# FFN block: router logits accumulate in the idle hT PSUM banks with one sigmoid per group read from PSUM; layer-norm statistics and normalisation rescheduled; PE warm-up matmuls added

A Trainium2 kernel in raw Bass, reviewed for correctness before it was run.

## The reference

~~~python
import numpy as np
import jax
import jax.numpy as jnp
def _softmax(x, axis=-1):
    return jax.nn.softmax(x, axis=axis)
def _gelu(x):
    return jax.nn.gelu(x, approximate=True)
def _silu(x):
    return jax.nn.silu(x)
def _sigmoid(x):
    return jax.nn.sigmoid(x)
def _layernorm(x, axis=-1, eps=1e-05):
    m = jnp.mean(x, axis=axis, keepdims=True)
    v = jnp.var(x, axis=axis, keepdims=True)
    return (x - m) / jnp.sqrt(v + eps)
def _scatter_add(tgt, idx, src, axis=0):
    return tgt.at[idx].add(src)
def _segment_sum(src, seg, n):
    return jax.ops.segment_sum(src, seg, n)
kernel_name = 'mk_macaron_d1_jaxref_r4_f7536b'
def setup_inputs(seed: int=0):
    np.random.seed(seed)
    _w = jnp.asarray
    def _L0_attn_setup():
        import jax, jax.numpy as jnp
        import numpy as np
        D_MODEL = 256
        D_STATE = 64
        D_HEAD = 64
        N_HEADS = 16
        D_INNER = D_HEAD * N_HEADS
        K = 4
        BATCH = 4
        SEQ = 1024
        LN_EPS = 1e-05
        def _ssd_scan(xh, Bm, Cm, A_param):
            A_disc = jnp.exp(-jnp.exp(A_param))
            def step(h, inp):
                x_t, B_t, C_t = inp
                h = h * A_disc + B_t[:, None, None, :] * x_t[..., None]
                y_t = jnp.einsum('bhdn,bn->bhd', h, C_t)
                return (h, y_t)
            b = xh.shape[0]
            h0 = jnp.zeros((b, N_HEADS, D_HEAD, D_STATE), xh.dtype)
            xs = (jnp.swapaxes(xh, 0, 1), jnp.swapaxes(Bm, 0, 1), jnp.swapaxes(Cm, 0, 1))
            _, ys = jax.lax.scan(step, h0, xs)
            return jnp.swapaxes(ys, 0, 1)
        key = jax.random.key(seed)
        k0, k1, k2, k3, k4 = jax.random.split(key, 5)
        x = jax.random.normal(k0, (BATCH, SEQ, D_MODEL), jnp.float32)
        in_proj_w = jax.random.normal(k1, (2 * D_INNER + 2 * D_STATE, D_MODEL), jnp.float32) / np.sqrt(D_MODEL).astype(np.float32)
        conv_w = jax.random.normal(k2, (D_INNER, 1, K), jnp.float32) * 0.5
        conv_b = jax.random.normal(k3, (D_INNER,), jnp.float32) * 0.1
        A_param = jnp.broadcast_to(-jnp.log(jnp.arange(1, D_STATE + 1, dtype=jnp.float32))[None, None, :], (N_HEADS, D_HEAD, D_STATE))
        ln_w = jnp.ones((D_INNER,), jnp.float32)
        ln_b = jnp.zeros((D_INNER,), jnp.float32)
        out_proj_w = jax.random.normal(k4, (D_MODEL, D_INNER), jnp.float32) / np.sqrt(D_INNER).astype(np.float32)
        return {'x': x, 'in_proj_w': in_proj_w, 'conv_w': conv_w, 'conv_b': conv_b, 'A_param': A_param, 'ln_w': ln_w, 'ln_b': ln_b, 'out_proj_w': out_proj_w}
    _L0_attn_in = _L0_attn_setup()
    def _L0_ffn_setup():
        import jax, jax.numpy as jnp
        import numpy as np
        B, S, H = (1, 512, 256)
        E, K = (16, 4)
        G, TG = (4, 2)
        I_MOE = 128
        N_SH = 2
        SCALE = 2.5
        def _mlp(x, gw, uw, dw):
            return jax.nn.silu(x @ gw.T) * (x @ uw.T) @ dw.T
        def _route(x2d, router_weight, e_bias):
            T = x2d.shape[0]
            scores = jax.nn.sigmoid(x2d @ router_weight.T)
            sc = scores + e_bias[None, :]
            group_scores = jnp.sum(jax.lax.top_k(sc.reshape(T, G, E // G), 2)[0], axis=-1)
            _, gidx = jax.lax.top_k(group_scores, TG)
            gmask = jnp.zeros((T, G), sc.dtype).at[jnp.arange(T)[:, None], gidx].set(1.0)
            smask = jnp.repeat(gmask, E // G, axis=1)
            masked = jnp.where(smask > 0, sc, 0.0)
            _, tidx = jax.lax.top_k(masked, K)
            tw = jnp.take_along_axis(scores, tidx, axis=1)
            tw = tw / (jnp.sum(tw, axis=-1, keepdims=True) + 1e-20)
            tw = tw * SCALE
            return (tidx, tw)
        def _moe_forward(hidden_states, router_weight, e_bias, gate_w, up_w, down_w, sh_gate_w, sh_up_w, sh_down_w):
            orig_shape = hidden_states.shape
            x = hidden_states.reshape(-1, H)
            T = x.shape[0]
            tidx, tw = _route(x, router_weight, e_bias)
            g = jnp.einsum('th,eih->tei', x, gate_w)
            u = jnp.einsum('th,eih->tei', x, up_w)
            h = jax.nn.silu(g) * u
            yo = jnp.einsum('tei,ehi->teh', h, down_w)
            combine = jnp.zeros((T, E), tw.dtype).at[jnp.arange(T)[:, None], tidx].add(tw)
            routed = jnp.einsum('te,teh->th', combine, yo)
            shared = _mlp(hidden_states.reshape(-1, H), sh_gate_w, sh_up_w, sh_down_w)
            return (routed + shared).reshape(orig_shape)
        key = jax.random.key(seed)
        ks = jax.random.split(key, 9)
        s = 0.02
        return {'hidden_states': jax.random.normal(ks[0], (B, S, H), jnp.float32), 'router_weight': jax.random.normal(ks[1], (E, H), jnp.float32) * s, 'e_bias': jnp.zeros((E,), jnp.float32), 'gate_w': jax.random.normal(ks[2], (E, I_MOE, H), jnp.float32) * s, 'up_w': jax.random.normal(ks[3], (E, I_MOE, H), jnp.float32) * s, 'down_w': jax.random.normal(ks[4], (E, H, I_MOE), jnp.float32) * s, 'sh_gate_w': jax.random.normal(ks[5], (N_SH * I_MOE, H), jnp.float32) * s, 'sh_up_w': jax.random.normal(ks[6], (N_SH * I_MOE, H), jnp.float32) * s, 'sh_down_w': jax.random.normal(ks[7], (H, N_SH * I_MOE), jnp.float32) * s}
    _L0_ffn_in = _L0_ffn_setup()
    _d = {'L0_attn_x': _L0_attn_in['x'], 'L0_attn_in_proj_w': _L0_attn_in['in_proj_w'], 'L0_attn_conv_w': _L0_attn_in['conv_w'], 'L0_attn_conv_b': _L0_attn_in['conv_b'], 'L0_attn_A_param': _L0_attn_in['A_param'], 'L0_attn_ln_w': _L0_attn_in['ln_w'], 'L0_attn_ln_b': _L0_attn_in['ln_b'], 'L0_attn_out_proj_w': _L0_attn_in['out_proj_w'], 'L0_ffn_router_weight': _L0_ffn_in['router_weight'], 'L0_ffn_e_bias': _L0_ffn_in['e_bias'], 'L0_ffn_gate_w': _L0_ffn_in['gate_w'], 'L0_ffn_up_w': _L0_ffn_in['up_w'], 'L0_ffn_down_w': _L0_ffn_in['down_w'], 'L0_ffn_sh_gate_w': _L0_ffn_in['sh_gate_w'], 'L0_ffn_sh_up_w': _L0_ffn_in['sh_up_w'], 'L0_ffn_sh_down_w': _L0_ffn_in['sh_down_w']}
    _x0 = _d['L0_attn_x']
    _d['L0_attn_x'] = jax.random.normal(jax.random.fold_in(jax.random.key(seed), 1), (4, 1024, 256), dtype=_x0.dtype)
    del _x0
    return _d
def reference(L0_attn_x, L0_attn_in_proj_w, L0_attn_conv_w, L0_attn_conv_b, L0_attn_A_param, L0_attn_ln_w, L0_attn_ln_b, L0_attn_out_proj_w, L0_ffn_router_weight, L0_ffn_e_bias, L0_ffn_gate_w, L0_ffn_up_w, L0_ffn_down_w, L0_ffn_sh_gate_w, L0_ffn_sh_up_w, L0_ffn_sh_down_w):
    def _L0_attn_ref(x, in_proj_w, conv_w, conv_b, A_param, ln_w, ln_b, out_proj_w):
        import jax, jax.numpy as jnp
        import numpy as np
        D_MODEL = 256
        D_STATE = 64
        D_HEAD = 64
        N_HEADS = 16
        D_INNER = D_HEAD * N_HEADS
        K = 4
        BATCH = 4
        SEQ = 1024
        LN_EPS = 1e-05
        def _ssd_scan(xh, Bm, Cm, A_param):
            A_disc = jnp.exp(-jnp.exp(A_param))
            def step(h, inp):
                x_t, B_t, C_t = inp
                h = h * A_disc + B_t[:, None, None, :] * x_t[..., None]
                y_t = jnp.einsum('bhdn,bn->bhd', h, C_t)
                return (h, y_t)
            b = xh.shape[0]
            h0 = jnp.zeros((b, N_HEADS, D_HEAD, D_STATE), xh.dtype)
            xs = (jnp.swapaxes(xh, 0, 1), jnp.swapaxes(Bm, 0, 1), jnp.swapaxes(Cm, 0, 1))
            _, ys = jax.lax.scan(step, h0, xs)
            return jnp.swapaxes(ys, 0, 1)
        b, L, _ = x.shape
        xBC = x @ in_proj_w.T
        xc = xBC[..., :D_INNER]
        z = xBC[..., D_INNER:2 * D_INNER]
        Bm = xBC[..., 2 * D_INNER:2 * D_INNER + D_STATE]
        Cm = xBC[..., 2 * D_INNER + D_STATE:]
        xt = jnp.swapaxes(xc, 1, 2)
        y = jax.lax.conv_general_dilated(xt, conv_w, window_strides=(1,), padding=[(K - 1, 0)], feature_group_count=D_INNER, dimension_numbers=('NCH', 'OIH', 'NCH'))
        xc = jnp.swapaxes(y + conv_b[None, :, None], 1, 2)
        xc = jax.nn.silu(xc)
        xh = xc.reshape(b, L, N_HEADS, D_HEAD)
        yssd = _ssd_scan(xh, Bm, Cm, A_param).reshape(b, L, D_INNER)
        yg = yssd * jax.nn.silu(z)
        mu = yg.mean(-1, keepdims=True)
        var = yg.var(-1, keepdims=True)
        yn = (yg - mu) / jnp.sqrt(var + LN_EPS) * ln_w + ln_b
        return yn @ out_proj_w.T
    def _L0_ffn_ref(hidden_states, router_weight, e_bias, gate_w, up_w, down_w, sh_gate_w, sh_up_w, sh_down_w):
        import jax, jax.numpy as jnp
        import numpy as np
        B, S, H = (1, 512, 256)
        E, K = (16, 4)
        G, TG = (4, 2)
        I_MOE = 128
        N_SH = 2
        SCALE = 2.5
        def _mlp(x, gw, uw, dw):
            return jax.nn.silu(x @ gw.T) * (x @ uw.T) @ dw.T
        def _route(x2d, router_weight, e_bias):
            T = x2d.shape[0]
            scores = jax.nn.sigmoid(x2d @ router_weight.T)
            sc = scores + e_bias[None, :]
            group_scores = jnp.sum(jax.lax.top_k(sc.reshape(T, G, E // G), 2)[0], axis=-1)
            _, gidx = jax.lax.top_k(group_scores, TG)
            gmask = jnp.zeros((T, G), sc.dtype).at[jnp.arange(T)[:, None], gidx].set(1.0)
            smask = jnp.repeat(gmask, E // G, axis=1)
            masked = jnp.where(smask > 0, sc, 0.0)
            _, tidx = jax.lax.top_k(masked, K)
            tw = jnp.take_along_axis(scores, tidx, axis=1)
            tw = tw / (jnp.sum(tw, axis=-1, keepdims=True) + 1e-20)
            tw = tw * SCALE
            return (tidx, tw)
        def _moe_forward(hidden_states, router_weight, e_bias, gate_w, up_w, down_w, sh_gate_w, sh_up_w, sh_down_w):
            orig_shape = hidden_states.shape
            x = hidden_states.reshape(-1, H)
            T = x.shape[0]
            tidx, tw = _route(x, router_weight, e_bias)
            g = jnp.einsum('th,eih->tei', x, gate_w)
            u = jnp.einsum('th,eih->tei', x, up_w)
            h = jax.nn.silu(g) * u
            yo = jnp.einsum('tei,ehi->teh', h, down_w)
            combine = jnp.zeros((T, E), tw.dtype).at[jnp.arange(T)[:, None], tidx].add(tw)
            routed = jnp.einsum('te,teh->th', combine, yo)
            shared = _mlp(hidden_states.reshape(-1, H), sh_gate_w, sh_up_w, sh_down_w)
            return (routed + shared).reshape(orig_shape)
        return _moe_forward(hidden_states, router_weight, e_bias, gate_w, up_w, down_w, sh_gate_w, sh_up_w, sh_down_w)
    x = L0_attn_x
    x = x + 0.5 * _L0_ffn_ref(_layernorm(x, axis=-1), L0_ffn_router_weight, L0_ffn_e_bias, L0_ffn_gate_w, L0_ffn_up_w, L0_ffn_down_w, L0_ffn_sh_gate_w, L0_ffn_sh_up_w, L0_ffn_sh_down_w)
    x = x + _L0_attn_ref(_layernorm(x, axis=-1), L0_attn_in_proj_w, L0_attn_conv_w, L0_attn_conv_b, L0_attn_A_param, L0_attn_ln_w, L0_attn_ln_b, L0_attn_out_proj_w)
    x = x + 0.5 * _L0_ffn_ref(_layernorm(x, axis=-1), L0_ffn_router_weight, L0_ffn_e_bias, L0_ffn_gate_w, L0_ffn_up_w, L0_ffn_down_w, L0_ffn_sh_gate_w, L0_ffn_sh_up_w, L0_ffn_sh_down_w)
    return x
_drawn_inputs = setup_inputs
def setup_inputs(seed=0):
    import zlib
    import numpy as np
    out = dict(_drawn_inputs(seed))
    spreads = {'L0_attn_ln_w': (1.0, 0.2), 'L0_attn_ln_b': (0.0, 0.1), 'L0_ffn_e_bias': (0.0, 0.52)}
    factors = {'L0_ffn_router_weight': 8.0,
     'L0_ffn_gate_w': 4.041,
     'L0_ffn_up_w': 4.003,
     'L0_ffn_down_w': 4.011,
     'L0_ffn_sh_gate_w': 3.55,
     'L0_ffn_sh_up_w': 3.536,
     'L0_ffn_sh_down_w': 3.525}
    for name, (base, spread) in spreads.items():
        noise = np.random.default_rng([zlib.crc32(name.encode()), seed]).standard_normal(out[name].shape)
        drawn = base * np.exp(spread * noise) if base else spread * noise
        out[name] = jnp.asarray(drawn.astype(out[name].dtype))
    for name, factor in factors.items():
        out[name] = (out[name] * factor).astype(out[name].dtype)
    return out
~~~

## The kernel before

This version passed the check below.

Parts that the change does not touch are left out, as marked.

~~~python
from contextlib import ExitStack
import concourse.bass as bass
from concourse import mybir
P = 128
D = 256
KT = D // P
TOK = 4096
TILE = 512
SUB = TILE // P
NT = TOK // TILE
E = 16
SH = 2
NU = SH + E
GROUPS = 4
EPG = E // GROUPS
NB = TOK // P
GT = (2, 4, 2)
NG = len(GT)
TILE0 = [sum(GT[0:g]) for g in range(NG)]
GB = [SUB * n for n in GT]
GMAX = max(GB)
NP = NB // 2
PAIR0 = [2 * t for t in TILE0]
RP = [(4 * n + E) // 4 * 2 for n in GB]
XG_OF = (0, 1, 0)
XQ = 4
YO = 4
GBUF = 4
PIECES_W = [(0, SH), (SH, SH + 6), (SH + 6, SH + 11), (SH + 11, NU)]
NORMALIZE_AT = {("route", 2): 2, ("both", 4): 3, ("both", 6): 4, ("both", 7): 5, ("shared", 8): 6, ("shared", 9): 7}
LATE = (10, 11)
PER = 6
WORDS = [(2 * n + PER - 1) // PER for n in RP]
ROUND = 8388608.0
SENTINEL = -3.0e38
TAKEN = -2.0e38
LN_EPS = 1e-5
DI = 1024
CT = DI // P
NST = 64
HALF = P // 2
TAPS = 4
BATCH = 4
PAIRS = DI // 2
COL_Z, COL_BC, COL_CB = DI, 2 * DI, 2 * DI + P
NCOL = 2 * DI + 2 * P
MAX_RATE = 1.25
# ... lines 48 to 51 left out
ALU = mybir.AluOpType
ACT = mybir.ActivationFunctionType
AX = mybir.AxisListType
# ... lines 55 to 60 left out
def combine_at(g, b):
    return (16 + 2 * b) if g == 0 else (3 + 7 * b // 4)
def ffn_events():
    for r in range(0, 4):
        yield "route", r
    for r in range(4, 8):
        yield "both", r
    for r in range(8, 12):
        yield "route", r
    for r in (8, 9, 0, 1):
        yield "shared", r
    for r in range(12, 16):
        yield "route", r
    for i in range(RP[0]):
        yield "routed", (0, i)
    for r in (2, 3):
        yield "shared", r
    for g in range(1, NG):
        for i in range(RP[g]):
            yield "routed", (g, i)
    for r in (12, 13, 14, 15) + LATE:
        yield "shared", r
UNITS_OF = {"route": 0, "both": SH, "shared": SH, "routed": 1}
EVENTS = list(ffn_events())
OUTPUTS = [(kind, n) for kind, n in EVENTS if kind != "route"]
def ffn_block(nc, ctx, whole, consts, label, src, dst, scratch, w, shared_sems, nth):
    ident, upper, ones_m = consts["ident"], consts["upper"], consts["ones"]
    def sb(name, shape, dt=F32):
        return ctx.enter_context(nc.sbuf_tensor(f"{label}_{name}", shape, dt))
    def psum(name, shape):
        return ctx.enter_context(nc.psum_tensor(f"{label}_{name}", shape, F32))
    def sem(name):
        if name not in shared_sems:
            shared_sems[name] = whole.enter_context(nc.semaphore(f"ffn_{name}"))
        return shared_sems[name]
    def sems(name, n):
        return [sem(f"{name}{i}") for i in range(n)]
    xT_ps = psum("xT_ps", [P, 2, TILE])
    gu_ps = psum("gu_ps", [P, 2, TILE])
    hT_ps = psum("hT_ps", [P, 2, TILE])
    y_ps = psum("y_ps", [P, 2, TILE])
    wgu = sb("wgu", [P, NU, KT, 2 * P])
    wd = sb("wd", [P, NU, D])
    wr = sb("wr", [P, KT, E])
    xn = sb("xn", [P, NB, D])
    xin = sb("xin", [P, NT, SUB, D])
# ... lines 107 to 121 left out
    nbias = sb("nbias", [P, NT, SUB])
    score_of = [sb("score0", [P, GMAX * E]), sb("score1", [P, GMAX * E])]
    sc_of = sb("sc", [P, GMAX * E])
    pmax_of = sb("pmax", [P, GMAX * GROUPS * 2])
# ... lines 126 to 145 left out
    seg = [sb(f"seg{g}", [P, E, GB[g]]) for g in range(2)]
    rows = [sb(f"rows{g}", [P, GB[g], 4], U32) for g in range(NG)]
    w4 = [sb(f"w4_{g}", [P, GB[g], 4]) for g in range(NG)]
    e_of = sb("e_of", [P, 1])
    words = [sb(f"words{g}", [1, WORDS[g]], I32) for g in range(NG)]
    small_in = sem("small_in")
    w_in = sems("w_in", len(PIECES_W))
    init_done = sem("init_done")
    filled = sems("filled", 2)
    x_in = sems("x_in", NT)
    q_in = sems("q_in", XQ)
    var_ready = sem("var_ready")
    rstd_ready = sem("rstd_ready")
    nbias_ready = sem("nbias_ready")
    xn_ready = sem("xn_ready")
    xT_in_psum = sem("xT_in_psum")
    xT_ready = sem("xT_ready")
    logits_in_psum = sem("logits_in_psum")
    logits_copied = sem("logits_copied")
    score_ready = sem("score_ready")
    mask_ready = sem("mask_ready")
    counts_in_psum = sem("counts_in_psum")
    counts_copied = sem("counts_copied")
    rows_ready = sem("rows_ready")
    weights_ready = sem("weights_ready")
    e_ready = sem("e_ready")
    words_in_psum = sem("words_in_psum")
    words_ready = sem("words_ready")
    scattered = sems("scattered", NG)
    gu_ready = sem("gu_ready")
    silu_done = sem("silu_done")
# ... lines 177 to 186 left out
    chain = sem("chain")
    xg = [scratch["xg"][XG_OF[g]] for g in range(NG)]
    yg = scratch["yg"]
    src_v = src.rearrange("(t p s) d -> t p s d", p=P, s=SUB)
    dst_v = dst.rearrange("(t p s) d -> t p s d", p=P, s=SUB)
    xg_v = [a.rearrange("(q p s) d -> q p s d", p=P, s=SUB) for a in xg]
    yg_v = [a.rearrange("(q p s) d -> q p s d", p=P, s=SUB) for a in yg]
    at_event = {e: k for k, e in enumerate(EVENTS)}
    ROUTES = [(k, n) for k, (kind, n) in enumerate(EVENTS) if kind in ("route", "both")]
    COUNT_AT = [("both", 4), ("shared", 0), ("routed", (0, 5))]
    PACK_AT = [("both", 6), ("routed", (0, 1)), ("routed", (0, 9))]
    fresh = nth == 0
    def group_of_pair(r):
        return max(g for g in range(NG) if PAIR0[g] <= r)
    def routed_before(g):
        return sum(RP[0:g])
# ... lines 203 to 206 left out
    def unit_table():
        j = yy = 0
        table = []
        for k, (kind, n) in enumerate(EVENTS):
            for u in range(UNITS_OF[kind]):
                table.append((kind, n, u, yy))
                j += 1
            yy += kind != "route"
        return table
    UNITS = unit_table()
    def routed_units(j):
        return sum(kind == "routed" for kind, _, _, _ in UNITS[0:j])
    def done_at(j):
        if j < 2:
            return None
        kind, n, u, yy = UNITS[j - 2]
        return (kind, n, yy) if u == UNITS_OF[kind] - 1 else None
    block = ctx.enter_context(nc.Block())
    @block.sync
    def _(sp):
# ... lines 227 to 247 left out
        def store_tile(t):
            sp.wait_ge(combined, SUB * (t + 1))
            if 2 * t + 1 in LATE:
                sp.wait_ge(part_out, outputs_before(("both", "shared"), [m for _, m in OUTPUTS].index(2 * t + 1)) + 1)
            sp.dma_start(dst_v[t], xin[:, t]).then_inc(stored, 16)
        sp.dma_start(wr[:], w["router"]).then_inc(small_in, 16)
        sp.dma_start(bias[:], w["e_bias"].partition_broadcast(P)).then_inc(small_in, 16)
        for t in range(NT):
# ... lines 256 to 278 left out
        for i in range(RP[2]):
            store_y(2, i)
            if i % 2 == 0 and XQ + i // 2 < RP[2] // 2:
                load_quad(2, XQ + i // 2)
            for t in range(TILE0[1], TILE0[2]):
# ... lines 284 to 290 left out
    def _(pool):
        G = nc.gpsimd
# ... lines 293 to 301 left out
        pool.wait_ge(init_done, 5 + fresh)
        def rstd_of(t):
            pool.wait_ge(var_ready, t + 1)
            G.tensor_tensor(rstd[:, t], var[:, t], half_neg[:], ALU.pow).then_inc(rstd_ready, 1)
        def scatter(g, b):
            for k in range(4):
                G.indirect_dma_start(xg[g], bass.IndirectOffsetOnAxis(ap=rows[g][:, b, k:k + 1], axis=0),
                                     xn[:, SUB * TILE0[g] + b, :], None, bounds_check=2 * RP[g] * P - 1,
                                     oob_is_err=False).then_inc(scattered[g], 16)
        def scatter_group(g):
            pool.wait_ge(rows_ready, g + 1)
            if fresh and g < 2:
                pool.wait_ge(filled[g], 16 * (RP[g] // 2))
            if XG_OF[g] != g:
                pool.wait_ge(xT_in_psum, at_event["routed", (XG_OF[g], RP[XG_OF[g]] - 1)] + 1)
            for b in range(GB[g]):
                scatter(g, b)
                if g == 0 and b in (1, 2, 4, 6):
                    rstd_of(4 if b == 1 else 4 + b // 2)
        def gather_group(g):
            upto = routed_before(g + 1)
            for s in range(YO):
                pool.wait_ge(yo_stored[s], 16 * len(range(s, upto, YO)))
            for b in range(GB[g]):
                n = SUB * TILE0[g] + b
                if n >= GBUF:
                    pool.wait_ge(combined, n - GBUF + 1)
                for k in range(4):
                    G.indirect_dma_start(gbuf[:, n % GBUF, k, :], None, yg[g],
                                         bass.IndirectOffsetOnAxis(ap=rows[g][:, b, k:k + 1], axis=0),
                                         bounds_check=2 * RP[g] * P - 1,
                                         oob_is_err=False).then_inc(gathered[n % GBUF], 16)
        for t in range(4):
            rstd_of(t)
        scatter_group(0)
        scatter_group(1)
        scatter_group(2)
        gather_group(0)
        gather_group(1)
        gather_group(2)
    @block.scalar
    def _(act):
        A = nc.scalar
        def normalize(t):
            act.wait_ge(x_in[t], 16)
            act.wait_ge(nbias_ready, t + 1)
            for s in range(SUB):
                A.activation(xn[:, t * SUB + s, :], xin[:, t, s, :], ACT.Identity, bias=nbias[:, t, s:s + 1],
                             scale=rstd[:, t, s:s + 1]).then_inc(xn_ready, 1)
        def take_xT(k):
            act.wait_ge(xT_in_psum, k + 1)
            A.copy(xT[:, k % 2], xT_ps[:, k % 2]).then_inc(xT_ready, 1)
        def copy_logits(r, k):
            g = group_of_pair(r)
            act.wait_ge(logits_in_psum, r + 1)
            if g == 2 and r == PAIR0[2]:
                act.wait_ge(weights_ready, 1)
            a = 2 * (r - PAIR0[g]) * E
            A.copy(score_of[g % 2][:, a:a + 2 * E], xT_ps[:, k % 2, 0:2 * E]).then_inc(logits_copied, 1)
        def squash(g):
            act.wait_ge(logits_copied, PAIR0[g] + 2 * GT[g])
            part = score_of[g % 2][:, 0:GB[g] * E]
            A.activation(part, part, ACT.Sigmoid).then_inc(score_ready, 1)
        def silu(j):
            act.wait_ge(gu_ready, j + 1)
            if UNITS[j][0] == "routed":
                A.activation(sg[:, j % 2, :].rearrange("p (s i) -> p s i", s=2),
                             gu_ps[:, j % 2].rearrange("p (s c) -> p s c", s=2)[:, :, 0:P], ACT.Silu).then_inc(silu_done, 1)
            else:
                A.activation(sg[:, j % 2, :], gu_ps[:, j % 2, 0:2 * P], ACT.Silu).then_inc(silu_done, 1)
        def take_y(g, i, yy):
            n = routed_before(g) + i
            act.wait_ge(y_in_psum, yy + 1)
            if n >= YO:
                act.wait_ge(yo_stored[n % YO], 16 * (n // YO))
            A.copy(yo[:, n % YO, :], y_ps[:, yy % 2]).then_inc(y_out, 1)
        normalize(0)
        take_xT(0)
        normalize(1)
        j = 0
        for k, (kind, n) in enumerate(EVENTS):
            if k + 1 < len(EVENTS):
                take_xT(k + 1)
            if kind in ("route", "both"):
                copy_logits(n, k)
                for g in range(NG):
                    if n + 1 == PAIR0[g] + 2 * GT[g]:
                        squash(g)
            if (kind, n) in NORMALIZE_AT:
                normalize(NORMALIZE_AT[kind, n])
            for u in range(UNITS_OF[kind]):
                silu(j)
                if done_at(j) and done_at(j)[0] == "routed":
                    take_y(*done_at(j)[1], done_at(j)[2])
                j += 1
    @block.vector
    def _(dve):
        V = nc.vector
        links = [0]
        def link(ins):
# ... lines 402 to 404 left out
        def new_chain():
            dve.sem_clear(chain)
            links[0] = 0
        def statistics(t):
            new_chain()
            dve.wait_ge(x_in[t], 16)
# ... lines 411 to 414 left out
            V.tensor_scalar(var[:, t], mv[:, t, :, 1], LN_EPS, None, ALU.add).then_inc(var_ready, 1)
        def shift_of(t):
            dve.wait_ge(rstd_ready, t + 1)
            V.scalar_tensor_tensor(out=nbias[:, t], in0=mv[:, t, :, 0], scalar=-1.0, in1=rstd[:, t],
# ... lines 419 to 425 left out
        def route_group_sums(g):
            new_chain()
            dve.wait_ge(score_ready, g + 1)
            v, pmax, pmin = by_group(sc_of, g), pair_of(pmax_of, g), pair_of(pmin_of, g)
            top1, mid1, mid2, gsum = (by_block(a, g, GROUPS) for a in (top1_of, mid1_of, mid2_of, gsum_of))
            link(V.tensor_tensor(by_block(sc_of, g, E), by_block(score_of[g % 2], g, E),
                                 bias[:].unsqueeze(1).broadcast_to([P, GB[g], E]), ALU.add))
            link(V.tensor_tensor(pmax, v[:, :, :, 0:EPG:2], v[:, :, :, 1:EPG:2], ALU.max))
# ... lines 434 to 465 left out
        def copy_counts(g, k):
            dve.wait_ge(counts_in_psum, g + 1)
            V.tensor_copy(counts_of[:, 0:2 * GB[g] * E], xT_ps[:, k % 2, 0:2 * GB[g] * E]).then_inc(counts_copied, 1)
            dve.wait_ge(counts_copied, g + 1)
        def place_bases(g):
# ... lines 471 to 509 left out
        def copy_words(g, k):
            dve.wait_ge(words_in_psum, g + 1)
            V.tensor_copy(words[g][:], xT_ps[0:1, k % 2, 0:WORDS[g]]).then_inc(words_ready, 1)
        def route_weights(g):
            new_chain()
# ... lines 515 to 529 left out
        def gate(j):
            dve.wait_ge(silu_done, j + 1)
            if UNITS[j][0] == "routed":
                V.tensor_tensor(h[:, j % 2, :].rearrange("p (s i) -> p s i", s=2),
                                gu_ps[:, j % 2].rearrange("p (s c) -> p s c", s=2)[:, :, P:2 * P],
                                sg[:, j % 2, :].rearrange("p (s i) -> p s i", s=2), ALU.mult).then_inc(h_ready, 1)
            else:
                V.tensor_tensor(hT[:, j % 4], gu_ps[:, j % 2, 2 * P:4 * P], sg[:, j % 2, :], ALU.mult).then_inc(hT_done[j % 2], 1)
        def take_hT(j):
            dve.wait_ge(hT_in_psum, routed_units(j) + 1)
            V.tensor_copy(hT[:, j % 4], hT_ps[:, j % 2, 0:2 * P]).then_inc(hT_done[j % 2], 1)
        def take_part(r, yy):
            dve.wait_ge(y_in_psum, yy + 1)
            if r in LATE:
                dve.wait_ge(combined, 2 * r + 2)
            part = xin[:, r // 2, 2 * (r % 2):2 * (r % 2) + 2, :].rearrange("p s d -> p (s d)")
            V.scalar_tensor_tensor(out=part, in0=y_ps[:, yy % 2], scalar=0.5, in1=part,
                                   op0=ALU.mult, op1=ALU.add).then_inc(part_out, 1)
        def combine(g, b):
# ... lines 549 to 551 left out
            if r not in LATE:
                dve.wait_ge(part_out, outputs_before(("both", "shared"), [m for _, m in OUTPUTS].index(r)) + 1)
            dve.wait_ge(gathered[n % GBUF], 64 * (nth * NB // GBUF + n // GBUF + 1))
            for k in range(4):
# ... lines 556 to 579 left out
        for g in range(GROUPS):
            V.memset(later[:, g:g + 1], float(GROUPS - 1 - g))
        link(V.memset(seek_of[:], SENTINEL))
        dve.wait_ge(init_done, 5 + fresh)
        dve.wait_ge(small_in, 32)
        statistics(0)
        statistics(1)
        shift_of(0)
        shift_of(1)
        statistics(2)
        statistics(3)
        shift_of(2)
        j = 0
        for k, (kind, n) in enumerate(EVENTS):
            if (kind, n) == ("route", 3):
                shift_of(3)
                for i in range(3):
                    route_piece(0, i)
            for u in range(UNITS_OF[kind]):
                gate(j)
                if j >= 1 and UNITS[j - 1][0] == "routed":
                    take_hT(j - 1)
                if done_at(j) and done_at(j)[0] != "routed":
                    take_part(*done_at(j)[1:])
                j += 1
            for g in range(NG):
                if (kind, n) == COUNT_AT[g]:
                    copy_counts(g, k)
                if (kind, n) == PACK_AT[g]:
                    copy_words(g, k)
            if (kind, n) == ("both", 4):
                route_piece(0, 5)
                route_piece(0, 6)
                statistics(4)
            if (kind, n) == ("both", 5):
                statistics(5)
                route_piece(0, 7)
                shift_of(4)
            if (kind, n) == ("both", 6):
                route_piece(0, 8)
                statistics(6)
                shift_of(5)
            if (kind, n) == ("both", 7):
                route_piece(0, 9)
                statistics(7)
                shift_of(6)
            if (kind, n) == ("route", 11):
                shift_of(7)
                route_piece(1, 0)
            if (kind, n) == ("shared", 8):
                route_piece(1, 1)
            if (kind, n) == ("shared", 9):
                route_piece(1, 2)
            if (kind, n) == ("shared", 0):
                route_piece(1, 5)
            if (kind, n) == ("shared", 1):
                route_piece(1, 6)
            if (kind, n) == ("route", 13):
                route_piece(1, 7)
            if (kind, n) == ("route", 15):
                route_piece(1, 8)
            if (kind, n) == ("routed", (0, 0)):
                route_piece(1, 9)
            if kind == "routed" and n[0] == 0 and n[1] > 0:
                route_piece(2, n[1] - 1)
            if kind == "routed" and n[0] > 0:
                for b in range(GB[n[0] - 1]):
                    if combine_at(n[0] - 1, b) == n[1]:
                        combine(n[0] - 1, b)
            if (kind, n) == ("shared", 12):
                combine(1, 12)
                combine(1, 13)
            if (kind, n) == ("shared", 13):
                combine(1, 14)
                combine(1, 15)
            if (kind, n) == ("shared", 10):
                combine(2, 0)
                combine(2, 1)
            if (kind, n) == ("shared", 11):
                combine(2, 2)
                combine(2, 3)
# ... lines 661 to 663 left out
    @block.tensor
    def _(pe):
        T = nc.tensor
        def turn_x(k):
            kind, n = EVENTS[k]
            if kind == "routed":
                load = quad_no(n[0], n[1] // 2)
                pe.wait_ge(q_in[load % XQ], 16 * (load // XQ + 1))
                of = [xq[:, load % XQ, 2 * (n[1] % 2) + s, :] for s in range(2)]
            else:
                pe.wait_ge(xn_ready, SUB * (n // 2 + 1))
                of = [xn[:, 2 * n + s, :] for s in range(2)]
            if k >= 2 and EVENTS[k - 2][0] in ("route", "both"):
                pe.wait_ge(logits_copied, EVENTS[k - 2][1] + 1)
            for g in range(NG):
                if k >= 2 and EVENTS[k - 2] == COUNT_AT[g]:
                    pe.wait_ge(counts_copied, g + 1)
                if k >= 2 and EVENTS[k - 2] == PACK_AT[g]:
                    pe.wait_ge(words_ready, g + 1)
            for s in range(2):
                for d in range(KT):
                    c = (2 * d + s) * P
                    last = T.transpose(xT_ps[:, k % 2, c:c + P], of[s][:, d * P:(d + 1) * P], ident[:])
            last.then_inc(xT_in_psum, 1)
        def x_of(k, s, d):
            c = (2 * d + s) * P
            return xT[:, k % 2, c:c + P]
        def router(k, r):
            pe.wait_ge(xT_ready, k + 1)
            for s in range(2):
                for d in range(KT):
                    last = T.matmul(xT_ps[:, k % 2, s * E:(s + 1) * E], x_of(k, s, d), wr[:, d, :],
                                    start=(d == 0), stop=(d == KT - 1))
            last.then_inc(logits_in_psum, 1)
        def weight(of, e):
            if isinstance(e, int):
                return of[:, e, :]
            return of[:, bass.ds(e + SH, 1), :].rearrange("p o c -> p (o c)")
        def gate_up(j, k, experts):
            pe.wait_ge(xT_ready, k + 1)
            if j >= 2 and UNITS[j - 2][0] != "routed":
                pe.wait_ge(hT_done[j % 2], j // 2)
            if UNITS[j][0] == "routed":
                for s in range(2):
                    for d in range(KT):
                        last = T.matmul(gu_ps[:, j % 2, s * 2 * P:(s + 1) * 2 * P], x_of(k, s, d),
                                        weight(wgu[:, :, d, :], experts[s]), start=(d == 0), stop=(d == KT - 1))
            else:
                for half in range(2):
                    for d in range(KT):
                        last = T.matmul(gu_ps[:, j % 2, half * 2 * P:(half + 1) * 2 * P],
                                        wgu[:, experts[0], d, half * P:(half + 1) * P],
                                        xT[:, k % 2, 2 * d * P:2 * (d + 1) * P], start=(d == 0), stop=(d == KT - 1))
            last.then_inc(gu_ready, 1)
        def turn_h(j):
            pe.wait_ge(h_ready, routed_units(j) + 1)
            for s in range(2):
                last = T.transpose(hT_ps[:, j % 2, s * P:(s + 1) * P], h[:, j % 2, s * P:(s + 1) * P], ident[:])
            last.then_inc(hT_in_psum, 1)
        def down(j, yy, experts):
            pe.wait_ge(hT_done[j % 2], j // 2 + 1)
            if UNITS[j][0] != "routed":
                pe.wait_ge(hT_done[(j - 1) % 2], (j - 1) // 2 + 1)
            if yy >= 2:
                if OUTPUTS[yy - 2][0] == "routed":
                    pe.wait_ge(y_out, outputs_before(("routed",), yy - 1))
                else:
                    pe.wait_ge(part_out, outputs_before(("both", "shared"), yy - 1))
            kind = UNITS[j][0]
            units = [j] if kind == "routed" else [j - 1, j]
            for s in range(2):
                for i in units:
                    last = T.matmul(y_ps[:, yy % 2, s * D:(s + 1) * D], hT[:, i % 4, s * P:(s + 1) * P],
                                    weight(wd, experts[i][s]), start=(i == units[0]), stop=(i == units[-1]))
            last.then_inc(y_in_psum, 1)
        def count(g, k):
            pe.wait_ge(mask_ready, g + 1)
            if EVENTS[k][0] == "both":
                pe.wait_ge(logits_copied, EVENTS[k][1] + 1)
            pe.wait_ge(logits_copied, PAIR0[g] + 2 * GT[g])
            m, n = mask_of[:, 0:GB[g] * E], GB[g] * E
            T.matmul(xT_ps[:, k % 2, 0:n], upper[:], m, start=True, stop=True)
            T.matmul(xT_ps[:, k % 2, n:2 * n], ones_m[:], m, start=True, stop=True).then_inc(counts_in_psum, 1)
        def pack(g, k):
            pe.wait_ge(e_ready, g + 1)
            if EVENTS[k][0] == "both":
                pe.wait_ge(logits_copied, EVENTS[k][1] + 1)
            T.matmul(xT_ps[0:1, k % 2, 0:WORDS[g]], e_of[:], consts["nibble"][:, 0:WORDS[g]],
                     start=True, stop=True).then_inc(words_in_psum, 1)
        def load_word(g, q):
            return pe.value_load(words[g][0:1, q:q + 1], min_val=0, max_val=(1 << 4 * PER) - 1)
        pe.wait_ge(consts["ready"], consts["count"])
        pe.wait_ge(small_in, 32)
        turn_x(0)
        j = 0
        experts, word = {}, {}
        for k, (kind, n) in enumerate(EVENTS):
            if k + 1 < len(EVENTS):
                turn_x(k + 1)
            if kind in ("route", "both"):
                router(k, n)
            if kind == "routed" and n == (0, 0):
                for piece in range(1, len(PIECES_W)):
                    pe.wait_ge(w_in[piece], 32)
            for u in range(UNITS_OF[kind]):
                if j == 0:
                    pe.wait_ge(w_in[0], 32)
                if kind == "routed":
                    g, i = n
                    if i == 0:
                        pe.wait_ge(words_ready, g + 1)
                        word[g, 0] = load_word(g, 0)
                    ex = [(word[g, (2 * i + s) // PER] >> (4 * ((2 * i + s) % PER))) & 15 for s in range(2)]
                else:
                    ex = [u, u]
                gate_up(j, k, ex)
                experts[j] = ex
                if kind == "routed" and (2 * n[1] + 2) % PER == 0 and n[1] + 1 < RP[n[0]]:
                    word[n[0], (2 * n[1] + 2) // PER] = load_word(n[0], (2 * n[1] + 2) // PER)
                if done_at(j):
                    down(j - 2, done_at(j)[2], experts)
                if j >= 1 and UNITS[j - 1][0] == "routed":
                    turn_h(j - 1)
                j += 1
            for g in range(NG):
                if (kind, n) == COUNT_AT[g]:
                    count(g, k)
# ... lines 791 to 793 left out
def attn_block(nc, ctx, whole, consts, label, src, dst, scratch, w, used):
    ident = consts["ident"]
    def sb(name, shape, dt=F32):
        return ctx.enter_context(nc.sbuf_tensor(f"{label}_{name}", shape, dt))
    def psum(name, shape):
        return ctx.enter_context(nc.psum_tensor(f"{label}_{name}", shape, F32))
    def sem(name):
        return whole.enter_context(nc.semaphore(f"{label}_{name}"))
# ... lines 802 to 846 left out
    S = sb("S", [P, DI])
# ... lines 848 to 878 left out
    HALF_COL = NCOL // 2
    PIECES = [(HALF_COL, NCOL), (0, HALF_COL)]
# ... lines 881 to 885 left out
    INIT_P = 15
# ... lines 887 to 971 left out
    def _(pool):
# ... lines 973 to 980 left out
        G = nc.gpsimd
# ... lines 982 to 1005 left out
        make(G.affine_select(out=pick[:, 1:2], in_=ones[:, 0:1], compare_op=ALU.is_ge, fill=0.0, base=-HALF,
                             pattern=[[0, 1]], channel_multiplier=1))
        def rstd_of(t):
            pool.wait_ge(s["var_ready"], t + 1)
            G.tensor_tensor(rstd[:], var[:], half_neg[:], ALU.pow).then_inc(s["rstd_ready"], 1)
# ... lines 1011 to 1081 left out
    def _(act):
        A = nc.scalar
# ... lines 1084 to 1097 left out
        for n, (a, b) in enumerate(PIECES):
            act.wait_ge(s[f"w_in{n}"], 16)
            A.copy(win_hi[:, :, a:b], win_raw[n]).then_inc(s["w_hi"], 1)
        def round_xT(t, par):
            act.wait_ge(s["xT_in_psum"], t + 1)
            A.copy(xT_hi[:, par], mm_ps[:]).then_inc(s["xT_hi_ready"], 1)
        def copy_bc(t, par, i):
            act.wait_ge(s["bc_in_psum"], 2 * t + i + 1)
            after(act, "g_ready", 3 * t)
            A.copy(bc[:, i, :], mm_ps[:, i, :]).then_inc(s["bc_copied"], 1)
        def round_g(t, par):
            act.wait_ge(s["g_ready"], 3 * (t + 1))
            A.copy(g1_hi[:, par, :], g[:, 0, :]).then_inc(s["g_hi_ready"], 1)
            A.copy(g23_hi[:, 0, :], g[:, 1, :]).then_inc(s["g_hi_ready"], 1)
            A.copy(g23_hi[0:HALF, 1, :], g[0:HALF, 2, :]).then_inc(s["g_hi_ready"], 1)
        def round_bo(t, par):
            act.wait_ge(s["bo_in_psum"], t + 1)
            A.copy(bo_hi[:, par].rearrange("p q t -> p (q t)"), mm_ps[:, 0, :]).then_inc(s["bo_hi_ready"], 1)
        def round_m(t, par):
            act.wait_ge(s["m_masked"], t + 1)
            A.copy(m_hi[:, par], m_full[:]).then_inc(s["m_hi_ready"], 1)
        def copy_xp(t, par, j):
            act.wait_ge(s["xp_in_psum"], CT * t + j + 1)
# ... lines 1121 to 1127 left out
        def round_ynT(c):
            act.wait_ge(s["yn_in_psum"], c + 1)
            after(act, "out_in_psum", c)
            A.copy(ynT_hi[:].rearrange("p c t -> p (c t)"), zy_ps[:].rearrange("p b t -> p (b t)")).then_inc(s["ynT_hi_ready"], 1)
        def round_X(c):
            act.wait_ge(s["X_in_psum"], c + 1)
            after(act, "y_in_psum", c)
            A.copy(X_hi[:], xu_ps[:].rearrange("p b t -> p (b t)")).then_inc(s["X_hi_ready"], 1)
        def silu_z(c):
            act.wait_ge(s["z_in_psum"], c + 1)
# ... lines 1138 to 1147 left out
        for j in range(2, CT):
            if j == 2:
                act.wait_ge(s["bias_in_psum"], 1)
                A.copy(bias_out[:], y_ps[:, 0, 0:D]).then_inc(s["init_a"], 1)
            silu_x(0, 0, j - 2)
            copy_xp(0, 0, j)
            if j == 3:
                act.wait_ge(s["init_v"], 2)
                A.copy(wout[:, :, 0, :], wout_raw).then_inc(s["w_hi"], 1)
            if j == 4:
                round_g(0, 0)
# ... lines 1159 to 1170 left out
        def tile(t, par):
            nx = 1 - par
            for q in range(SUB):
# ... lines 1174 to 1178 left out
                with act.If(general == 0):
                    act.wait_ge(s["y_in_psum"], c + 1)
                    act.wait_ge(s["S_ready"], c + 1)
                    A.copy(S_hi[:], S[:]).then_inc(s["S_hi_ready"], 1)
                if q == 1:
                    round_g(t + 1, nx)
# ... lines 1185 to 1212 left out
    def _(dve):
        V = nc.vector
# ... lines 1215 to 1219 left out
        def new_chain():
            dve.sem_clear(s["chain"])
            links[0] = 0
        def statistics(t):
            new_chain()
            dve.wait_ge(s["x_in"], 16 * (t + 1))
# ... lines 1226 to 1229 left out
            V.tensor_scalar(var[:], mv[:, :, 1], LN_EPS, None, ALU.add).then_inc(s["var_ready"], 1)
        def normalize(t):
            dve.wait_ge(s["rstd_ready"], t + 1)
            after(dve, "xT_in_psum", t)
# ... lines 1234 to 1393 left out
    def _(pe):
# ... lines 1395 to 1398 left out
        def transpose_xn(t):
# ... lines 1400 to 1404 left out
            last.then_inc(s["xT_in_psum"], 1)
        def project(out, col, par):
            for k in range(KT):
                last = product(out, win_hi[:, k, col:col + P], win_lo[:, k, col:col + P], xT_hi[:, par, k, :],
                               xT_lo[:, par, k, :], k == 0, k == KT - 1)
            return last
        def project_bc(t, par):
            for i, col in enumerate((COL_BC, COL_CB)):
                if isinstance(t, int) and t == 0:
                    pe.wait_ge(s["xT_lo_ready"], 1)
                else:
                    pe.wait_ge(s["raw_ready"], CT * t + i + 1)
                project(mm_ps[:, i, :], col, par).then_inc(s["bc_in_psum"], 1)
        def project_x(t, par, j, before, count):
            pe.wait_ge(s[before], count)
            project(mm_ps[:, j % 2, :], j * P, par).then_inc(s["xp_in_psum"], 1)
        def decays(t, par):
            pe.wait_ge(s["raw_ready"], CT * t + (CT if isinstance(t, int) and t == 0 else 6))
            pe.wait_ge(s["g_lo_ready"], 3 * (t + 1))
            for q in range(SUB):
# ... lines 1425 to 1474 left out
        pe.wait_ge(s["init_p"], INIT_P)
        nc.tensor.matmul(zy_ps[:, 0, 0:1], ones, flag_f[:, 0:1], start=True, stop=True).then_inc(s["flag_sum"], 1)
        pe.wait_ge(s["w_lo_v"], 1)
        project_bc(0, 0)
# ... lines 1479 to 1502 left out
        def tile(t, par):
            nx = 1 - par
            for q in range(SUB):
# ... lines 1506 to 1511 left out
                with pe.If(general == 1):
                    nc.tensor.matmul(xu_ps[:, 0, 0:2], ident[:], pick[:], start=True, stop=True).then_inc(s["u_in_psum"], 1)
                with pe.Else():
                    if q == 0:
# ... lines 1516 to 1524 left out
                with pe.If(general == 1):
                    with pe.Fori(0, PAIRS) as pair:
                        pe.wait_ge(s["gh_ready"], 1)
                        pe.sem_clear(s["gh_ready"])
                        nc.tensor.matmul(y_ps[:].rearrange("p b t -> p (b t)")[:, bass.ds(pair * 2, 2)], gh, pick[:],
                                         start=True, stop=True).then_inc(s["pair_done"], 1)
                    nc.tensor.matmul(y_ps[:, 1, TILE - 2:TILE], gh, pick[:], start=True, stop=True).then_inc(s["y_in_psum"], 1)
                with pe.Else():
                    if q == 0:
# ... lines 1534 to 1572 left out
def program(nc, x, in_proj, out_proj, conv_w, conv_b, ln_w, ln_b, A, A_pairs, gate_up, down, router, e_bias, out):
    def scratch(name, shape):
        return nc.dram_tensor(name, shape, F32, kind="Internal").ap()
# ... lines 1576 to 1579 left out
    with ExitStack() as whole:
        def const(name, shape):
            return whole.enter_context(nc.sbuf_tensor(name, shape, F32))
        ident, upper, ones = const("ident", [P, P]), const("upper", [P, P]), const("ones", [P, P])
        row_no, nibble = const("row_no", [P, 1]), const("nibble", [P, max(WORDS)])
        ready = whole.enter_context(nc.semaphore("ident_ready"))
# ... lines 1586 to 1614 left out
def kernel(**inputs):
# ... lines 1616 to 1629 left out
    arrays = dict(
# ... lines 1631 to 1637 left out
        A=i[attn + "A_param"].reshape(DI, NST),
# ... lines 1639 to 1646 left out
    for name, a in arrays.items():
        data[f"in_{name}"] = np.ascontiguousarray(a)
        args.append(nc.dram_tensor(f"in_{name}", a.shape, mybir.dt.from_np(a.dtype), kind="ExternalInput").ap())
    args.append(nc.dram_tensor("out", (TOK, D), F32, kind="ExternalOutput").ap())
# ... lines 1651 to 1654 left out
~~~

## The change

The router's logits move out of the `xT_ps` banks into `hT_ps`, which is idle until the first routed expert runs. A whole group's logits then stay in PSUM, and one Sigmoid per group replaces the per-pair copies and the in-place activation. With the `logits_copied` handshake gone, the transposes of x no longer wait for logit copies. Statistics and shifts of tiles 4 and 5 move ahead of the event loop, group 0's last router runs before the next transpose, and 28 identity matmuls keep the tensor engine busy while the inputs load.

~~~diff
--- before.py
+++ after.py
@@ -26,12 +26,13 @@
 XQ = 4
 YO = 4
 GBUF = 4
 PIECES_W = [(0, SH), (SH, SH + 6), (SH + 6, SH + 11), (SH + 11, NU)]
-NORMALIZE_AT = {("route", 2): 2, ("both", 4): 3, ("both", 6): 4, ("both", 7): 5, ("shared", 8): 6, ("shared", 9): 7}
+NORMALIZE_AT = {("both", 4): 3, ("both", 6): 4, ("both", 7): 5, ("shared", 8): 6, ("shared", 9): 7}
 LATE = (10, 11)
 PER = 6
 WORDS = [(2 * n + PER - 1) // PER for n in RP]
+LOGITS = ((0, 0), (1, 0), (0, 2 * P))
 ROUND = 8388608.0
 SENTINEL = -3.0e38
 TAKEN = -2.0e38
 LN_EPS = 1e-5
@@ -160,9 +161,8 @@
     xn_ready = sem("xn_ready")
     xT_in_psum = sem("xT_in_psum")
     xT_ready = sem("xT_ready")
     logits_in_psum = sem("logits_in_psum")
-    logits_copied = sem("logits_copied")
     score_ready = sem("score_ready")
     mask_ready = sem("mask_ready")
     counts_in_psum = sem("counts_in_psum")
     counts_copied = sem("counts_copied")
@@ -315,10 +315,10 @@
             if XG_OF[g] != g:
                 pool.wait_ge(xT_in_psum, at_event["routed", (XG_OF[g], RP[XG_OF[g]] - 1)] + 1)
             for b in range(GB[g]):
                 scatter(g, b)
-                if g == 0 and b in (1, 2, 4, 6):
-                    rstd_of(4 if b == 1 else 4 + b // 2)
+                if g == 0 and b in (1, 2):
+                    rstd_of(5 + b)
         def gather_group(g):
             upto = routed_before(g + 1)
             for s in range(YO):
                 pool.wait_ge(yo_stored[s], 16 * len(range(s, upto, YO)))
@@ -330,9 +330,9 @@
                     G.indirect_dma_start(gbuf[:, n % GBUF, k, :], None, yg[g],
                                          bass.IndirectOffsetOnAxis(ap=rows[g][:, b, k:k + 1], axis=0),
                                          bounds_check=2 * RP[g] * P - 1,
                                          oob_is_err=False).then_inc(gathered[n % GBUF], 16)
-        for t in range(4):
+        for t in range(6):
             rstd_of(t)
         scatter_group(0)
         scatter_group(1)
         scatter_group(2)
@@ -350,19 +350,15 @@
                              scale=rstd[:, t, s:s + 1]).then_inc(xn_ready, 1)
         def take_xT(k):
             act.wait_ge(xT_in_psum, k + 1)
             A.copy(xT[:, k % 2], xT_ps[:, k % 2]).then_inc(xT_ready, 1)
-        def copy_logits(r, k):
-            g = group_of_pair(r)
-            act.wait_ge(logits_in_psum, r + 1)
-            if g == 2 and r == PAIR0[2]:
+        def squash(g):
+            act.wait_ge(logits_in_psum, PAIR0[g] + 2 * GT[g])
+            if g == 2:
                 act.wait_ge(weights_ready, 1)
-            a = 2 * (r - PAIR0[g]) * E
-            A.copy(score_of[g % 2][:, a:a + 2 * E], xT_ps[:, k % 2, 0:2 * E]).then_inc(logits_copied, 1)
-        def squash(g):
-            act.wait_ge(logits_copied, PAIR0[g] + 2 * GT[g])
-            part = score_of[g % 2][:, 0:GB[g] * E]
-            A.activation(part, part, ACT.Sigmoid).then_inc(score_ready, 1)
+            bank, col = LOGITS[g]
+            A.activation(score_of[g % 2][:, 0:GB[g] * E], hT_ps[:, bank, col:col + GB[g] * E],
+                         ACT.Sigmoid).then_inc(score_ready, 1)
         def silu(j):
             act.wait_ge(gu_ready, j + 1)
             if UNITS[j][0] == "routed":
                 A.activation(sg[:, j % 2, :].rearrange("p (s i) -> p s i", s=2),
@@ -379,15 +375,17 @@
         take_xT(0)
         normalize(1)
         j = 0
         for k, (kind, n) in enumerate(EVENTS):
+            if (kind, n) == ("route", 3):
+                squash(0)
+                normalize(2)
             if k + 1 < len(EVENTS):
                 take_xT(k + 1)
-            if kind in ("route", "both"):
-                copy_logits(n, k)
-                for g in range(NG):
-                    if n + 1 == PAIR0[g] + 2 * GT[g]:
-                        squash(g)
+            if (kind, n) == ("route", 11):
+                squash(1)
+            if (kind, n) == ("route", 15):
+                squash(2)
             if (kind, n) in NORMALIZE_AT:
                 normalize(NORMALIZE_AT[kind, n])
             for u in range(UNITS_OF[kind]):
                 silu(j)
@@ -588,12 +586,16 @@
         shift_of(1)
         statistics(2)
         statistics(3)
         shift_of(2)
+        shift_of(3)
+        statistics(4)
+        statistics(5)
+        shift_of(4)
+        shift_of(5)
         j = 0
         for k, (kind, n) in enumerate(EVENTS):
             if (kind, n) == ("route", 3):
-                shift_of(3)
                 for i in range(3):
                     route_piece(0, i)
             for u in range(UNITS_OF[kind]):
                 gate(j)
@@ -609,23 +611,19 @@
                     copy_words(g, k)
             if (kind, n) == ("both", 4):
                 route_piece(0, 5)
                 route_piece(0, 6)
-                statistics(4)
+                statistics(6)
             if (kind, n) == ("both", 5):
-                statistics(5)
+                statistics(7)
                 route_piece(0, 7)
-                shift_of(4)
             if (kind, n) == ("both", 6):
+                shift_of(6)
                 route_piece(0, 8)
-                statistics(6)
-                shift_of(5)
             if (kind, n) == ("both", 7):
+                shift_of(7)
                 route_piece(0, 9)
-                statistics(7)
-                shift_of(6)
             if (kind, n) == ("route", 11):
-                shift_of(7)
                 route_piece(1, 0)
             if (kind, n) == ("shared", 8):
                 route_piece(1, 1)
             if (kind, n) == ("shared", 9):
@@ -672,10 +670,8 @@
                 of = [xq[:, load % XQ, 2 * (n[1] % 2) + s, :] for s in range(2)]
             else:
                 pe.wait_ge(xn_ready, SUB * (n // 2 + 1))
                 of = [xn[:, 2 * n + s, :] for s in range(2)]
-            if k >= 2 and EVENTS[k - 2][0] in ("route", "both"):
-                pe.wait_ge(logits_copied, EVENTS[k - 2][1] + 1)
             for g in range(NG):
                 if k >= 2 and EVENTS[k - 2] == COUNT_AT[g]:
                     pe.wait_ge(counts_copied, g + 1)
                 if k >= 2 and EVENTS[k - 2] == PACK_AT[g]:
@@ -689,11 +685,16 @@
             c = (2 * d + s) * P
             return xT[:, k % 2, c:c + P]
         def router(k, r):
             pe.wait_ge(xT_ready, k + 1)
+            g = group_of_pair(r)
+            if r == PAIR0[2]:
+                pe.wait_ge(score_ready, 1)
+            bank, col = LOGITS[g]
+            col += 2 * (r - PAIR0[g]) * E
             for s in range(2):
                 for d in range(KT):
-                    last = T.matmul(xT_ps[:, k % 2, s * E:(s + 1) * E], x_of(k, s, d), wr[:, d, :],
+                    last = T.matmul(hT_ps[:, bank, col + s * E:col + (s + 1) * E], x_of(k, s, d), wr[:, d, :],
                                     start=(d == 0), stop=(d == KT - 1))
             last.then_inc(logits_in_psum, 1)
         def weight(of, e):
             if isinstance(e, int):
@@ -715,8 +716,10 @@
                                         wgu[:, experts[0], d, half * P:(half + 1) * P],
                                         xT[:, k % 2, 2 * d * P:2 * (d + 1) * P], start=(d == 0), stop=(d == KT - 1))
             last.then_inc(gu_ready, 1)
         def turn_h(j):
+            if UNITS[j][1] == (0, 0):
+                pe.wait_ge(score_ready, NG)
             pe.wait_ge(h_ready, routed_units(j) + 1)
             for s in range(2):
                 last = T.transpose(hT_ps[:, j % 2, s * P:(s + 1) * P], h[:, j % 2, s * P:(s + 1) * P], ident[:])
             last.then_inc(hT_in_psum, 1)
@@ -737,31 +740,30 @@
                                     weight(wd, experts[i][s]), start=(i == units[0]), stop=(i == units[-1]))
             last.then_inc(y_in_psum, 1)
         def count(g, k):
             pe.wait_ge(mask_ready, g + 1)
-            if EVENTS[k][0] == "both":
-                pe.wait_ge(logits_copied, EVENTS[k][1] + 1)
-            pe.wait_ge(logits_copied, PAIR0[g] + 2 * GT[g])
             m, n = mask_of[:, 0:GB[g] * E], GB[g] * E
             T.matmul(xT_ps[:, k % 2, 0:n], upper[:], m, start=True, stop=True)
             T.matmul(xT_ps[:, k % 2, n:2 * n], ones_m[:], m, start=True, stop=True).then_inc(counts_in_psum, 1)
         def pack(g, k):
             pe.wait_ge(e_ready, g + 1)
-            if EVENTS[k][0] == "both":
-                pe.wait_ge(logits_copied, EVENTS[k][1] + 1)
             T.matmul(xT_ps[0:1, k % 2, 0:WORDS[g]], e_of[:], consts["nibble"][:, 0:WORDS[g]],
                      start=True, stop=True).then_inc(words_in_psum, 1)
         def load_word(g, q):
             return pe.value_load(words[g][0:1, q:q + 1], min_val=0, max_val=(1 << 4 * PER) - 1)
         pe.wait_ge(consts["ready"], consts["count"])
+        for _ in range(28):
+            T.matmul(gu_ps[:, 0, 0:P], ident[:], ident[:], start=True, stop=True)
         pe.wait_ge(small_in, 32)
         turn_x(0)
         j = 0
         experts, word = {}, {}
         for k, (kind, n) in enumerate(EVENTS):
+            if (kind, n) == ("route", 3):
+                router(k, n)
             if k + 1 < len(EVENTS):
                 turn_x(k + 1)
-            if kind in ("route", "both"):
+            if kind in ("route", "both") and n != 3:
                 router(k, n)
             if kind == "routed" and n == (0, 0):
                 for piece in range(1, len(PIECES_W)):
                     pe.wait_ge(w_in[piece], 32)
~~~

## The check

The check is the build for the chip, then a run in the instruction-level simulator with its race detector on. The run must end, and the outputs must be finite and agree with the reference within bounds. The ways it can end:

A. it passes
B. a data race: two accesses to the same memory (SBUF, PSUM or DRAM) that nothing orders, a PSUM bank conflict among them
C. a semaphore race: a wait that different increments can meet, or an increment or clear that is not ordered with a wait and can change what the wait sees
D. deadlock or hang: instructions wait on each other for ever, whether the build finds the cycle, the simulator stops, or the run times out
E. NaN or inf turns up in an output or on the way
F. wrong values: finite, but they differ from the reference by more than the check allows
G. a read of memory that was never written or still holds another tile's data, or an access out of bounds
H. the build refuses the kernel: no space, an operand or instruction that the hardware rules do not allow, or a check of the builder such as low-precision accumulation
I. the chip stops the program with an error

## The review, before the run

**Logit regions.** `GB` is 8, 16, 8. `LOGITS` therefore gives group 0 bank 0 columns 0–127, group 1 bank 1 columns 0–255, and group 2 bank 0 columns 256–383. The largest start in group 1 is 2·7·16 = 224, and with s = 1 it ends at 256. Nothing overlaps or leaves its bank, and the column order matches the old copy into `score_of`.

**Accumulation flags.** Each 16-column group runs start, then stop, before the next start in that bank. The Trainium skill's PSUM page says a start clears written-bits over the bank but leaves the data. Finished logits survive later routers. `gu_ps` already used two consecutive groups per bank.

**hT_ps, PE against ACT.**
- `squash` waits for `logits_in_psum` at 4, 12 and 16. Routers still issue in order 0..15, one increment each. Router 3 is only hoisted, and `n != 3` stops a second call.
- Bank 0 is next written by router 12, behind `pe.wait_ge(score_ready, 1)`.
- Group 1 shares its bank with no other group.
- The first transpose of h waits `score_ready >= NG`, so all three sigmoids have read. The second routed unit takes the other bank later in PE order, so it is covered too.

**xT_ps without `logits_copied`.** `turn_x(k+2)` reuses bank k%2. Every event k has a `router` or `gate_up` that waits `xT_ready >= k+1` before iteration k+1 issues that transpose. `count` and `pack` follow such a wait in their own event. `counts_copied` and `words_ready` still guard the transposes two events later.

**xT.** `take_xT(k+2)` needs `turn_x(k+2)`, which PE issues after all of event k's matmuls. Hoisting router 3 keeps this true.

**score_of.** Group 2 reuses `score_of[0]`. `squash(2)` waits `weights_ready >= 1` before its only write.

**Cycle at route 3.** Router 3 needs `take_xT(3)`, which ACT issued in iteration 2. Then come `squash(0)`, `normalize(2)`, `turn_x(4)` (needs `xn_ready >= 12`) and `take_xT(4)`. PE issues router 3 before `turn_x(4)`, so the chain closes. Leaving the router behind the transpose would have deadlocked.

**Later squashes.** `squash(1)` follows `take_xT(12)`, whose transpose needs only tile 4. `squash(2)` follows `take_xT(20)`, as before.

**Statistics pipeline.**
- Pool computes rstd 0–5, then 6 and 7 after blocks 1 and 2 of scatter 0. DVE produces statistics and shifts 0..7 in order, so counts match indices.
- `shift_of(6)` needs `rows_ready >= 1`. The old `shift_of(4)` waited on the same event directly after `route_piece(0, 7)`, so rows are ready by that piece. The new wait comes one event later.
- Normalisation order remains 0..7, which `xn_ready` requires.

**Chain semaphore.** Fewer `statistics` calls sit between group 0's pieces 7, 8 and 9. Groups 1 and 2 already run those pieces with none between them, so the pieces do not depend on that separation.

**In-place xin.** `take_part` for a tile depends on y, hence on that tile's xn. Statistics and normalisation have read xin by then.

**Warm-up.** The matmuls write `gu_ps[:, 0, 0:P]` after the constants are ready. Nobody reads this result, and `gate_up(0)` overwrites it with start set, in PE order. In the second FFN this is an earlier PSUM write than before. DVE memsets and the SP load of `wr` already begin a block without waits, so the block boundary must order the engines.

**Numerics.** Sigmoid receives the same fp32 sums, without an intermediate copy. Score coverage is complete.

**Least trusted place.** The bank handover from logits to `turn_h`, with the unguarded warm-up writes at the second FFN's start next. Omitted lines could still use `logits_copied` or delay an x load, but nothing visible suggests it.

Chances: A 90%, B 3%, C 1.5%, D 2.5%, E 0.5%, F 1%, G 0.5%, H 0.8%, I 0.2%.

Forecast: A.

## The result

The version passed the check. It also gave the right result on a Trainium2 chip.

## Why

The version holds because every handshake that was removed is replaced by an order already in the code, or by one of the two new waits on `score_ready`.

**Logits in `hT_ps`.** `LOGITS = ((0, 0), (1, 0), (0, 2 * P))` with `GB` of 8, 16 and 8 gives columns 0–127 of bank 0, 0–255 of bank 1 and 256–383 of bank 0.

- Each 16-column product runs `start=(d == 0), stop=(d == KT - 1)` to its end before the next start. The Trainium skill's PSUM page says a start clears the written-bits of the bank and not its data, so finished logits stay while later pairs are added.
- Swapping the loops over `s` and `d`, so that two groups were open at once in one bank, would have lost partial sums (not run).

**PE writes against the sigmoid's reads.**

- Groups 0 and 2 share bank 0. Router 12 waits at `pe.wait_ge(score_ready, 1)`, so group 0's sigmoid has finished. Disjoint columns alone would not separate the two engines, because a collision goes by bank and quadrant. It may not be the only order: `count(0, k)` waits earlier in PE's stream for `mask_ready`, and DVE's `route_group_sums` for group 0 waits for `score_ready`, but the lines between the two are left out.
- The 8 "both" units and 8 "shared" units before it make the first routed unit j = 16, whose transposes go to bank 0. `pe.wait_ge(score_ready, NG)` stands before them and covers all three sigmoids. Unit 17 uses bank 1 later in PE order.

**The `xT_ps` banks.** Logits no longer land there, so only `take_xT` and the count and word copies read them. Event k's router or `gate_up` waits `xT_ready >= k + 1` before `turn_x(k + 2)` is issued. `counts_copied` and `words_ready` still guard the other two readers.

**Order at route 3.** In ACT's stream `squash(0)` now stands before `normalize(2)` and `take_xT(4)`; it used to follow both.

- `squash(0)` waits for `logits_in_psum` at 4, which needs router 3. `turn_x(4)` waits for `xn_ready` at 12, which needs `normalize(2)`.
- PE issues router 3 before `turn_x(4)`, and router 3's own input comes from `take_xT(3)`, issued in ACT's previous iteration.
- With router 3 behind `turn_x(4)`, PE would wait at that transpose for `normalize(2)`. ACT would wait earlier in its own stream, at `squash(0)`, for the router standing behind the transpose. That is a deadlock (not run).

**Statistics and rstd.** DVE's `shift_of(4)` and `shift_of(5)` now stand before its event loop. Pool therefore has to raise `rstd_ready` to 6 before `scatter_group(0)`, and `for t in range(6):` does so.

- Had the loop stayed at 4, with tiles 4 and 5 still inside the scatter, DVE would wait at `shift_of(4)` for Pool. Pool would wait at `pool.wait_ge(rows_ready, g + 1)` for routing pieces that stand later in DVE's stream (not run).
- Tiles 6 and 7 come from `rstd_of(5 + b)` at b = 1 and 2. `shift_of(6)` stands after `route_piece(0, 7)`, by which point the old code already relied on `rows_ready`.

**Warm-up.** The 28 matmuls come after the wait on `consts["ready"]`. They write part of `gu_ps` bank 0, which nobody reads before `gate_up(0)` overwrites it with a start, in PE order.

**What is not settled.** The lines for the x loads, the route pieces and the block boundaries are left out. The pass shows that they fit this schedule, but not which line does the work. No timing is shown, so any gain in speed is open.

## On a chip

A simulator pass leaves open whether the chip's PSUM behaves as modelled; the Trainium skill's PSUM page says the written-bits persist from the previous kernel and that colliding reads return wrong data. Each new matmul group begins with a start and the waits on `logits_in_psum` and `score_ready` keep PE's writes and ACT's reads of one bank apart, which rests on the code, and the version gave the right result on a Trainium2 chip.

## The review in hindsight

The forecast was right. The deciding step was the pair of checks on `hT_ps`: router 12 "behind `pe.wait_ge(score_ready, 1)`" and the first transpose of h behind `score_ready >= NG`. Between them they cover all three hand-overs of a bank from a sigmoid's read to a new PE write: router 12, and the transposes of units 16 and 17.

The second step that mattered was walking both streams at route 3. The review saw that `squash(0)` now precedes `take_xT(4)` and that the hoisted router is what closes the chain.

The rstd line is thinner. It says Pool "computes rstd 0–5" and that counts match, but it does not say why 4 and 5 had to leave the scatter. `shift_of(4)` now stands before the routing that the scatter waits for, so this was a possible cycle as real as the one at route 3. The conclusion is unaffected.

The doubt about the warm-up at the second FFN's start could not be closed from the printed lines; the review inferred that the block boundary orders the engines and listed the place second among those it trusted least.

## What to carry to other kernels

When a result moves to a PSUM bank that is idle for part of a kernel, list every later writer of that bank and find the wait that puts it after the last read; disjoint columns are not enough, since collisions go by bank and quadrant. When a handshake is removed, name the remaining wait that still orders each reuse of the old buffer. When a wait moves earlier in one engine's stream, walk the streams that feed it and check that the increment is issued before anything that depends on later work of the waiting engine.
